# A change to a kernel

A Trainium2 kernel in raw Bass. Each change is traced through the code before it is run; then its result is given, and at the end why.

## The inputs

From the reference program:

~~~python
kernel_name = 'mk_macaron_d1_jaxref_r8_4f74c4'
~~~

The reference program's inputs, by name, type and shape:

~~~text
L0_attn_x: float32 [32, 256, 128]
L0_attn_gamma: float32 [128]
L0_attn_W_qkv: float32 [128, 3072]
L0_attn_W_gates: float32 [128, 16]
L0_attn_b_gates: float32 [16]
L0_attn_W_out: float32 [1024, 128]
L0_ffn_W_r: float32 [128, 128]
L0_ffn_W_k: float32 [128, 128]
L0_ffn_W_v: float32 [128, 128]
L0_ffn_mu_r: float32 [128]
L0_ffn_mu_k: float32 [128]
~~~

## The kernel

This version passes the check below. Parts that the changes do not touch are left out, as marked.

~~~python
import numpy as np
import concourse.bass as bass
from concourse import mybir
from contextlib import ExitStack
TOKENS, DIM, HEADS, HEAD_DIM = 8192, 128, 16, 64
SEQ, WINDOW = 256, 32
GROUP = 512
# ... lines 8 to 14 stand in the diff
C_IDENT, C_EYE, C_MASK, C_BLOCK, C_SEL, C_KEYS, C_END = 0, 128, 160, 416, 544, 560, 688
WORK = [(0, "F"), (0, "out"), (0, "v1"), (0, "k2"),
        (1, "F"), (1, "out"), (1, "r2"), (1, "v2"),
        (2, "F"), (2, "out"), (2, "zT"), (2, "T1"), (2, "G"),
        (3, "F"), (3, "out"), (3, "T2"), (3, "k1"), (3, "r1")]
WORK_BANK = {use: 6 + i % 2 for i, use in enumerate(WORK)}
# ... lines 21 to 32 left out
    after = p[:, None] >= 32
    for k, half in enumerate((j <= q, j >= q, j <= q, (j >= q) & after)):
        c[:, C_KEYS + 32 * k:C_KEYS + 32 * k + 32] = np.where(half, 0.0, NEG)
    return c
def macaron(nc, x_in, gamma, w_qkv, w_gates, b_gates, w_out, w_r, w_k, w_v, mu_r, mu_k, consts, out):
# ... lines 38 to 41 left out
    out_tiles = out.rearrange("b (n p) c -> p (b n) c", p=128)
    ctx = ExitStack()
    with ctx:
        def sb(name, shape, dtype=f32):
            return ctx.enter_context(nc.sbuf_tensor(name, shape, dtype))
        def sem(name):
            return ctx.enter_context(nc.semaphore(name))
        cst = sb("cst", [128, C_END])
        ident = cst[:, C_IDENT:C_IDENT + 128]
        keys_seen = cst[:, C_KEYS:C_KEYS + 128].rearrange("p (f i q) -> p f i q", f=2, i=2)
        sel = cst[:, C_SEL:C_SEL + HEADS].unsqueeze(2).to_broadcast([128, HEADS, WINDOW])
        eye_bf = sb("eye_bf", [128, 32], bf16)
        mask_bf = sb("mask_bf", [128, 2, 128], bf16)
        blocks_r = sb("blocks_r", [128, 128], f32r)
        gam = sb("gam", [128, 1])
        mu = sb("mu", [128, 2])
# ... lines 58 to 60 left out
        fold_vo = sb("fold_vo", [128, HEADS, 128])
        ffn_wT = sb("ffn_wT", [128, 3, 128])
# ... lines 63 to 65 left out
        z_own = [sb(f"z_own{i}", [128, TILES, 2, DIM], f16) for i in range(2)]
        z_prev = [sb(f"z_prev{i}", [128, TILES, 2, DIM], f16) for i in range(2)]
# ... lines 68 to 72 left out
        U = sb("U", [128, HEADS, 4, WINDOW])
        P = [sb(f"P{i}", [128, 2, HQ]) for i in range(2)]
        P_hi = sb("P_hi", [128, 2, HQ], f16)
        P_lo = sb("P_lo", [128, 2, HQ], f16)
        shift_rows = sb("shift_rows", [128, HQ], f32r)
        factor_rows = sb("factor_rows", [128, HQ], f32r)
# ... lines 79 to 87 left out
        stats = sb("stats", [128, 3 * TILES, 6])
        mean_var = sb("mean_var", [128, 3 * TILES, 2])
        ra, rt, nscale, nbias = (sb(n, [128, 3 * TILES]) for n in ("ra", "rt", "nscale", "nbias"))
        y = [sb(f"y{i}", [128, TILES, DIM]) for i in range(2)]
        yT = [sb(f"yT{i}", [128, 2, SEQ + 1]) for i in range(2)]
        xr = [sb(f"xr{i}", [128, GROUP]) for i in range(2)]
        xk = [sb(f"xk{i}", [128, GROUP]) for i in range(2)]
        kact = [sb(f"kact{i}", [128, GROUP]) for i in range(2)]
        tanh_r = [sb(f"tanh_r{i}", [128, GROUP]) for i in range(2)]
        stage = t[1][:, :, :].rearrange("p h n -> p (h n)")
        wqkv_st = stage[:, 0:3072]
# ... lines 99 to 101 left out
        ps = ctx.enter_context(nc.psum_tensor("ps", [128, 8, 512], f32))
        S = ps[:, 0:2, :]
        def prod(i):
            return ps[:, 2 + i, :]
        def work(q, kind):
            return ps[:, WORK_BANK[q, kind], :]
# ... lines 108 to 113 stand in the diff
        s_scores, s_shiftrows, s_shift, s_exp, s_mask = (
            sem(n) for n in ("s_scores", "s_shiftrows", "s_shift", "s_exp", "s_mask"))
        s_frows, s_factor, s_pn, s_phi, s_plo = (sem(n) for n in ("s_frows", "s_factor", "s_pn", "s_phi", "s_plo"))
        s_u, s_uev, s_t, s_tev, s_out, s_outadd = (sem(n) for n in ("s_u", "s_uev", "s_t", "s_tev", "s_out", "s_outadd"))
        s_z, s_zTp, s_zT, s_zsplit, s_zhi, s_zlo, s_zk = (
            sem(n) for n in ("s_z", "s_zTp", "s_zT", "s_zsplit", "s_zhi", "s_zlo", "s_zk"))
        s_gp, s_g, s_gexp, s_stat = (sem(n) for n in ("s_gp", "s_g", "s_gexp", "s_stat"))
        s_y, s_yTp, s_yT, s_diff, s_mix, s_kp, s_relu, s_kact, s_rp, s_th, s_vp, s_gv, s_x = (
# ... lines 122 to 128 stand in the diff
            return 0 <= QUADS * s + q + 1 < QUADS * GROUPS
        def projected(s, q):
            return 0 <= QUADS * s + q - 1 < QUADS * GROUPS
        def heads_of(s, q):
            ahead = 2 if q == 3 else 1
# ... lines 134 to 141 stand in the diff
            return ps[:, bank, :].rearrange("p (j c) -> p j c", c=128)
# ... lines 143 to 155 stand in the diff
                cur = s % 2
                if group(s - 2):
                    sp.wait_ge(s_x[1], g - 1)
                    rows = bass.ds(TILES * (g - 2), TILES)
                    sp.dma_start(out_tiles[:, rows, :], x[:, rows, :]).then_inc(s_store, 16)
                if group(s + 2):
                    sp.wait_ge(s_zlo, g + 3)
                    if group(s):
                        sp.wait_ge(s_u, QUADS * g + QUADS)
                    sp.dma_start(z_own[cur][:, :, :, :], z_parts[:, :, :, :]).then_inc(s_zk, 16)
                    sp.dma_start(z_prev[cur][32:128, :, :, :], z_parts[0:96, :, :, :]).then_inc(s_zk, 16)
# ... lines 167 to 173 stand in the diff
            holder = {}
            def take(bank):
                if holder.get(bank) is not None:
                    pe.wait_ge(*holder[bank])
            def turn(bank, src, done, value, made, freed):
                pe.wait_ge(made, value)
                take(bank)
                for i in range(TILES):
                    op = pe.transpose(ps[:, bank, 128 * i:128 * i + 128], src[:, i, :], ident)
                op.then_inc(done, 1)
                holder[bank] = (freed, value)
            def ffn_k(bank, layer, gg):
                pe.wait_ge(s_mix[layer], gg + 1)
                take(bank)
                mm(ps[:, bank, :], ffn_wT[:, 1, :], xk[layer][:, :], start=True, stop=True).then_inc(s_kp[layer], 1)
                holder[bank] = (s_relu[layer], gg + 1)
# ... lines 190 to 195 left out
            def ffn_r(bank, layer, gg):
                by_tile(bank, xr[layer], ffn_wT[:, 0, :], s_rp[layer])
                holder[bank] = (s_th[layer], gg + 1)
            def ffn_v(bank, layer, gg):
                pe.wait_ge(s_kact[layer], gg + 1)
                by_tile(bank, kact[layer], ffn_wT[:, 2, :], s_vp[layer])
                holder[bank] = (s_gv[layer], gg + 1)
# ... lines 203 to 241 left out
            def folded_vo(hb, banks):
                for bank in banks:
                    take(bank)
                for j in range(4 * hb, 4 * hb + 4):
                    for odd in range(2):
                        i = fold(banks[odd], j, odd, 16, wo)
# ... lines 248 to 253 stand in the diff
                for j in range(3):
                    i = pe.transpose(ps[:, 7, 128 * j:128 * j + 128], ffn_st[:, j, :], ident)
# ... lines 256 to 275 stand in the diff
                        pe.wait_ge(s_foldlo, h // 4 + 2)
                    query_head((4, 5, 2, 3)[h % 4], h, h + 1)
# ... lines 278 to 292 left out
            def slot(g, s, quads):
# ... lines 294 to 336 left out
                def folded_queries(q):
                    ahead, heads = heads_of(s, q)
                    if heads and q == 3:
# ... lines 340 to 367 stand in the diff
                        scores(q)
# ... lines 369 to 386 stand in the diff
                            mm(S[:, i, :], blocks_r[:, :], shift_rows[:, :], start=False, stop=True,
                               skip_group_check=True).then_inc(s_shift, 1)
                    if s >= 0:
# ... lines 390 to 407 stand in the diff
            def turned(bank, layer, gg):
                act.wait_ge(s_yTp[layer], gg + 1)
                act.activation(yT[layer][:, :, 1:], ps[:, bank, :].rearrange("p (b n) -> p b n", b=2),
                               ACT.Copy).then_inc(s_yT[layer], 1)
            def relu(bank, layer, gg):
                act.wait_ge(s_kp[layer], gg + 1)
                act.activation(kact[layer][:, :], ps[:, bank, :], ACT.Relu).then_inc(s_relu[layer], 1)
            def tanh(bank, layer, gg):
                if gg > 0:
                    act.wait_ge(s_x[layer], gg)
                act.wait_ge(s_rp[layer], gg + 1)
                act.activation(tanh_r[layer][:, :], ps[:, bank, :], ACT.Tanh, scale=0.5).then_inc(s_th[layer], 1)
# ... lines 420 to 428 left out
            def scaled_weights(part):
                act.wait_ge(s_wqkv[part], 16)
                rows = wqkv_st[:, 1024 * part:1024 * part + 1024]
                act.activation(rows, rows, ACT.Copy, scale=gam[:, 0:1]).then_inc(s_scaled, 1)
            def weights_out(b):
                act.wait_ge(s_tr, b + 2)
                act.activation(wT_st[:, 4 * b:4 * b + 4, :], fold_bank(b), ACT.Copy,
                               scale=HEAD_DIM ** -0.5 if b < 2 else 1.0).then_inc(s_trc, 1)
# ... lines 437 to 441 left out
            def folded_vo_out(hb, banks):
                act.wait_ge(s_fold, 3 + hb)
# ... lines 444 to 449 stand in the diff
                act.activation(ffn_wT[:, 2, :], ps[:, 7, 256:384], ACT.Copy, scale=0.25).then_inc(s_trc, 1)
                act.wait_ge(s_pad, 1)
# ... lines 452 to 469 stand in the diff
                    query_out((4, 5, 2, 3)[h % 4], 0, h)
                    if h == 2:
                        relu(6, 0, 1)
# ... lines 473 to 476 left out
                    if h == 12:
                        turned_z(6, 1)
                        act.wait_ge(s_mix[0], 2)
                        turned(7, 0, 2)
# ... lines 481 to 509 stand in the diff
                    if q == 2 and group(s + 2):
                        turned_z(WORK_BANK[2, "zT"], g + 2)
                    if q == 2 and group(s + 3):
                        turned(WORK_BANK[2, "T1"], 0, g + 3)
                    if q == 1 and group(s - 2):
                        tanh(WORK_BANK[1, "r2"], 1, g - 2)
                    if q == 3 and group(s - 1):
# ... lines 517 to 534 stand in the diff
                        act.wait_ge(s_zk, 48 * (g + 2))
                        act.activation(z_parts[:, :, 0, :], z[:, :, :], ACT.Copy).then_inc(s_zhi, 1)
                        gate_exp(g + 2)
                    if q == 3 and group(s + 3):
# ... lines 539 to 544 stand in the diff
            def link(op):
                links[0] += 1
                count = links[0]
                op.then_inc(s_link, 1)
                yield
                dve.wait_ge(s_link, count)
            def together(*chains):
                chains = list(chains)
                while chains:
                    chains = [c for c in chains if next(c, "end") != "end"]
# ... lines 555 to 560 left out
            def moments(which, gg, tiles):
                for i in tiles:
                    op = dve.bn_stats(stats[:, TILES * which + i, :], x[:, bass.ds(TILES * gg + i, 1), :])
                return op
# ... lines 565 to 586 left out
            def mix(layer, gg):
                dve.wait_ge(s_diff[layer], gg + 1)
                before = yT[layer][:, :, 0:SEQ]
                diff = xk[layer][:, :].rearrange("p (b n) -> p b n", b=2)
                dve.scalar_tensor_tensor(xr[layer][:, :].rearrange("p (b n) -> p b n", b=2), diff,
                                         mu[:, 0:1], before, ALU.mult, ALU.add)
                dve.scalar_tensor_tensor(diff, diff, mu[:, 1:2], before, ALU.mult, ALU.add).then_inc(s_mix[layer], 1)
            def gated(bank, layer, gg):
                dve.wait_ge(s_th[layer], gg + 1)
                dve.wait_ge(s_vp[layer], gg + 1)
                dve.scalar_tensor_tensor(tanh_r[layer][:, :], tanh_r[layer][:, :], 1.0, ps[:, bank, :], ALU.add,
                                         ALU.mult).then_inc(s_gv[layer], 1)
# ... lines 599 to 602 left out
            def z_split(gg):
                dve.wait_ge(s_zT, gg + 1)
# ... lines 605 to 607 left out
            def gate_sum(bank, gg):
                dve.wait_ge(s_gp, gg + 1)
# ... lines 610 to 615 stand in the diff
                        c = TILES * which + i
# ... lines 617 to 625 stand in the diff
                    dve.tensor_tensor(rows, rows, tanh_r[0][:, :].rearrange("p (n c) -> p n c", c=DIM),
                                      ALU.add).then_inc(s_x[0], 1)
                def fold_low(n):
                    hb, odd = n // 2, n % 2
                    dve.wait_ge(s_foldhi, n + 1)
                    dve.tensor_tensor(fold_heads(fold_qk[1], odd, hb), fold_bank(2 * odd + hb),
                                      fold_heads(fold_qk[0], odd, hb).bitcast(f32), ALU.subtract).then_inc(s_foldlo, 1)
# ... lines 633 to 635 left out
                together(linked(scale_and_bias(0, 4)))
                normalised(0, y[0], 0, s_y[0])
# ... lines 638 to 658 stand in the diff
                together(link(moments(2, 0, range(TILES))))
# ... lines 660 to 673 stand in the diff
                dve.wait_ge(s_wgates, 32)
                dve.tensor_scalar(wg[:, :], wg[:, :], gam[:, 0:1], None, ALU.mult).then_inc(s_wg, 1)
# ... lines 676 to 679 left out
                dve.wait_ge(s_x[0], 2)
# ... lines 681 to 696 left out
            def slot(g, s, quads):
# ... lines 698 to 745 left out
                def sums(q):
# ... lines 747 to 763 left out
                    dve.tensor_tensor(factor_rows[:, :].rearrange("p (h q) -> p h q", q=32), sel,
                                      f_turned[:, :].unsqueeze(1).to_broadcast([128, HEADS, 32]), ALU.mult
                                      ).then_inc(s_frows, 1)
                for q in quads:
                    quad = QUADS * g + q
# ... lines 769 to 778 stand in the diff
                        mix(0, g + 3)
# ... lines 780 to 796 stand in the diff
                    if q == 1 and group(s - 2):
                        gated(WORK_BANK[1, "v2"], 1, g - 2)
# ... lines 799 to 801 left out
                    if q == 2 and group(s + 2):
                        z_split(g + 2)
# ... lines 804 to 809 stand in the diff
                pool.wait_ge(s_yT[layer], gg + 1)
                pool.tensor_tensor(xk[layer][:, :].rearrange("p (b n) -> p b n", b=2), yT[layer][:, :, 1:],
                                   yT[layer][:, :, 0:SEQ], ALU.subtract).then_inc(s_diff[layer], 1)
            def square(layer, gg):
                pool.wait_ge(s_relu[layer], gg + 1)
                pool.tensor_tensor(kact[layer][:, :], kact[layer][:, :], kact[layer][:, :],
                                   ALU.mult).then_inc(s_kact[layer], 1)
            def add(layer, gg):
                pool.wait_ge(s_gv[layer], gg + 1)
                rows = x[:, bass.ds(TILES * gg, TILES), :]
                pool.tensor_tensor(rows, rows, tanh_r[layer][:, :].rearrange("p (n c) -> p n c", c=DIM),
                                   ALU.add).then_inc(s_x[layer], 1)
            def slot(g, s, quads):
# ... lines 823 to 844 left out
            difference(0, 1)
            square(0, 1)
# ... lines 847 to 852 stand in the diff
    import numpy as _np
    import concourse.bacc as _bacc
# ... lines 855 to 866 left out
~~~

## The check

Each version is built for the chip and then run in the instruction-level simulator with its race detector on. The run must end, and the outputs must be finite and agree with the reference within bounds. A version can fail by a data race, a semaphore race, a deadlock, NaN or inf, wrong values, a read of memory that it has not written, or a refusal by the build. The simulator fills memory that was never written with NaN and refuses most reads of bytes that still belong to an earlier tile.

## Change 1, to the kernel above

~~~diff
--- before.py
+++ after.py
@@ -8,7 +8,7 @@
 GROUPS = TOKENS // GROUP
 TILES = GROUP // 128
 QUADS = TILES
-LAST = GROUPS + 1
+LAST = GROUPS - 1
 HQ = HEADS * WINDOW
 EPS = 1e-5
 NEG = -1e30
@@ -108,6 +108,7 @@
         s_ident, s_const, s_ffn_weights, s_mu, s_gam, s_wgates, s_wout = (
             sem(n) for n in ("s_ident", "s_const", "s_ffn_weights", "s_mu", "s_gam", "s_wgates", "s_wout"))
         s_wqkv = [sem(n) for n in ("s_wq", "s_wk", "s_wv")]
+        s_norm1 = sem("s_norm1")
         s_load0, s_load1, s_loadrest = (sem(n) for n in ("s_load0", "s_load1", "s_loadrest"))
         s_pad, s_scaled, s_wg, s_tr, s_trc = (sem(n) for n in ("s_pad", "s_scaled", "s_wg", "s_tr", "s_trc"))
         s_fold, s_foldhi, s_foldlo, s_foldvo = (sem(n) for n in ("s_fold", "s_foldhi", "s_foldlo", "s_foldvo"))
@@ -122,7 +123,12 @@
             [sem(f"{n}{i + 1}") for i in range(2)]
             for n in ("s_y", "s_yTp", "s_yT", "s_diff", "s_mix", "s_kp", "s_relu", "s_kact", "s_rp", "s_th", "s_vp",
                       "s_gv", "s_x"))
+        s_ey, s_eyTp, s_eyT, s_ediff, s_emix, s_ekp, s_ekact, s_erelu, s_erp, s_eth, s_evp, s_egv, s_ex = (
+            sem(n) for n in ("s_ey", "s_eyTp", "s_eyT", "s_ediff", "s_emix", "s_ekp", "s_ekact", "s_erelu", "s_erp",
+                             "s_eth", "s_evp", "s_egv", "s_ex"))
         s_link, s_store = sem("s_link"), sem("s_store")
+        def half(h):
+            return slice(SEQ * h, SEQ * h + SEQ)
         def group(s):
             return 0 <= s < GROUPS
         def scored(s, q):
@@ -134,8 +140,9 @@
             return (ahead, [4 * ((q + 1) % 4) + j for j in range(4)]) if group(s + ahead) else (ahead, [])
         def each_slot(slot):
             slot(-1, -1, (QUADS - 1,))
-            for s in range(LAST + 1):
+            for s in range(GROUPS - 1):
                 slot(s, s, range(QUADS))
+            slot(GROUPS - 1, GROUPS - 1, range(QUADS - 1))
         def fold_heads(dst, odd, hb):
             return dst[:, 8 * hb + odd:8 * hb + odd + 7:2, :]
         def fold_bank(bank):
@@ -143,13 +150,19 @@
         block = ctx.enter_context(nc.Block())
         @block.sync
         def _(sp):
+            def weights_in(part):
+                c = slice(1024 * part, 1024 * part + 1024)
+                sp.dma_start(wqkv_st[:, c], w_qkv[:, c]).then_inc(s_wqkv[part], 16)
             sp.dma_start(x[:, 0:TILES, :], x_tiles[:, 0:TILES, :]).then_inc(s_load0, 16)
             sp.dma_start(cst[:, 0:128], consts[:, 0:128]).then_inc(s_ident, 16)
             sp.dma_start(ffn_st[:, 1, :], w_k).then_inc(s_ffn_weights, 16)
             sp.dma_start(ffn_st[:, 0, :], w_r).then_inc(s_ffn_weights, 16)
             sp.dma_start(ffn_st[:, 2, :], w_v).then_inc(s_ffn_weights, 16)
             sp.dma_start(x[:, TILES:2 * TILES, :], x_tiles[:, TILES:2 * TILES, :]).then_inc(s_load1, 16)
+            weights_in(0)
+            weights_in(1)
             sp.dma_start(cst[:, 128:], consts[:, 128:]).then_inc(s_const, 16)
+            weights_in(2)
             sp.dma_start(wout_st, w_out.rearrange("(j p) c -> p j c", p=128)).then_inc(s_wout, 16)
             sp.dma_start(x[:, 2 * TILES:, :], x_tiles[:, 2 * TILES:, :]).then_inc(s_loadrest, 16)
             def slot(g, s, quads):
@@ -167,7 +180,14 @@
                     sp.dma_start(z_prev[cur][0:32, 1:TILES, :, :], z_parts[96:128, 0:TILES - 1, :, :]).then_inc(s_zk, 16)
             slot(-2, -2, ())
             each_slot(slot)
-            sp.wait_ge(s_store, 16 * GROUPS)
+            rows = slice(TILES * (GROUPS - 2), TILES * (GROUPS - 1))
+            sp.wait_ge(s_x[1], GROUPS - 1)
+            sp.dma_start(out_tiles[:, rows, :], x[:, rows, :]).then_inc(s_store, 16)
+            for h in range(2):
+                rows = slice(TILES * (GROUPS - 1) + 2 * h, TILES * (GROUPS - 1) + 2 * h + 2)
+                sp.wait_ge(s_ex, h + 1)
+                sp.dma_start(out_tiles[:, rows, :], x[:, rows, :]).then_inc(s_store, 16)
+            sp.wait_ge(s_store, 16 * (GROUPS + 1))
         @block.tensor
         def _(pe):
             mm = pe.matmul
@@ -248,6 +268,84 @@
                 i.then_inc(s_fold, 1)
                 for bank in banks:
                     holder[bank] = (s_foldvo, hb + 1)
+            def factor(bank, quad):
+                pe.wait_ge(s_frows, quad + 1)
+                take(bank)
+                mm(ps[:, bank, :], blocks_r[:, :], factor_rows[:, :], start=True, stop=True).then_inc(s_factor, 1)
+                holder[bank] = (s_pn, quad + 1)
+            def output(bank, quad):
+                pe.wait_ge(s_uev, 4 * quad + 4)
+                take(bank)
+                for h in range(HEADS):
+                    op = mm(ps[:, bank, 0:128], U[:, h, :, :].rearrange("p b q -> p (b q)"),
+                            fold_vo[:, h, :], start=(h == 0), stop=(h == HEADS - 1))
+                op.then_inc(s_out, 1)
+                holder[bank] = (s_outadd, quad + 1)
+            def products(quad):
+                gg, q = quad // QUADS, quad % QUADS
+                if q == 0:
+                    pe.wait_ge(s_zk, 48 * (gg + 1))
+                pe.wait_ge(s_phi, quad + 1)
+                for b in range(4):
+                    take(2 + b)
+                sides = (z_own[gg % 2], z_prev[gg % 2])
+                for low in range(2):
+                    for i in range(2):
+                        for b in range(4):
+                            r = slice(32 * b, 32 * b + 32)
+                            mm(prod(b), sides[i][r, q, low, :], P_hi[r, i, :], start=(low == 0 and i == 0), stop=False)
+                pe.wait_ge(s_plo, quad + 1)
+                for i in range(2):
+                    for b in range(4):
+                        r = slice(32 * b, 32 * b + 32)
+                        op = mm(prod(b), sides[i][r, q, 0, :], P_lo[r, i, :], start=False, stop=(i == 1))
+                op.then_inc(s_u, 1)
+                for b in range(4):
+                    holder[2 + b] = (s_uev, 4 * quad + b + 1)
+            def epilogue():
+                last, gg = QUADS * GROUPS - 1, GROUPS - 2
+                def turn_half(bank, h):
+                    pe.wait_ge(s_ey, h + 1)
+                    take(bank)
+                    for i in range(2):
+                        op = pe.transpose(ps[:, bank, 128 * i:128 * i + 128], y[0][:, 2 * h + i, :], ident)
+                    op.then_inc(s_eyTp, 1)
+                    holder[bank] = (s_eyT, h + 1)
+                def k_half(bank, h):
+                    pe.wait_ge(s_emix, 2 * h + 1)
+                    take(bank)
+                    mm(ps[:, bank, 0:SEQ], ffn_wT[:, 1, :], kact[0][:, half(h)], start=True, stop=True).then_inc(s_ekp, 1)
+                    holder[bank] = (s_erelu, h + 1)
+                def by_tile_half(bank, h, src, weights, done, freed):
+                    take(bank)
+                    for i in range(2):
+                        c = slice(SEQ * h + 128 * i, SEQ * h + 128 * i + 128)
+                        op = mm(ps[:, bank, 128 * i:128 * i + 128], src[:, c], weights, start=True, stop=True)
+                    op.then_inc(done, 1)
+                    holder[bank] = (freed, h + 1)
+                def r_half(bank, h):
+                    pe.wait_ge(s_emix, 2 * h + 2)
+                    by_tile_half(bank, h, xr[0], ffn_wT[:, 0, :], s_erp, s_eth)
+                def v_half(bank, h):
+                    pe.wait_ge(s_ekact, h + 1)
+                    by_tile_half(bank, h, kact[0], ffn_wT[:, 2, :], s_evp, s_egv)
+                holder[0] = holder[1] = (s_exp, 2 * last + 2)
+                factor(7, last)
+                turn(0, y[1], s_yTp[1], gg + 1, s_y[1], s_yT[1])
+                output(6, last - 1)
+                turn_half(1, 0)
+                products(last)
+                ffn_k(7, 1, gg)
+                ffn_r(0, 1, gg)
+                output(6, last)
+                k_half(1, 0)
+                r_half(2, 0)
+                ffn_v(3, 1, gg)
+                v_half(4, 0)
+                turn_half(5, 1)
+                k_half(7, 1)
+                r_half(0, 1)
+                v_half(1, 1)
             def prologue():
                 pe.wait_ge(s_ident, 16)
                 pe.wait_ge(s_ffn_weights, 16 * 3)
@@ -256,20 +354,20 @@
                 i.then_inc(s_tr, 1)
                 holder[7] = (s_trc, 1)
                 turn(6, y[0], s_yTp[0], 1, s_y[0], s_yT[0])
+                transposed_weights(0)
                 ffn_k(7, 0, 0)
                 ffn_r(6, 0, 0)
-                transposed_weights(0)
+                transposed_weights(1)
                 ffn_v(7, 0, 0)
-                transposed_weights(1)
-                transposed_weights(2)
                 pe.wait_ge(s_trc, 5)
                 folded_qk(0)
                 folded_qk(1)
                 turn(6, y[0], s_yTp[0], 2, s_y[0], s_yT[0])
+                transposed_weights(2)
+                turn(7, z, s_zTp, 1, s_z, s_zT)
                 pe.wait_ge(s_trc, 7)
                 pe.wait_ge(s_wout, 16)
                 folded_vo(0, (4, 5))
-                turn(7, z, s_zTp, 1, s_z, s_zT)
                 pe.wait_ge(s_zsplit, 1)
                 for h in range(HEADS):
                     if h % 8 == 0:
@@ -340,28 +438,6 @@
                         pe.wait_ge(s_zsplit, g + ahead + 1)
                     for j, h in enumerate(heads):
                         query_head(2 + j, h, HEADS * (g + ahead) + h + 1)
-                def products(q):
-                    quad = QUADS * g + q
-                    if q == 0:
-                        pe.wait_ge(s_zk, 48 * (g + 1))
-                    pe.wait_ge(s_phi, quad + 1)
-                    for b in range(4):
-                        take(2 + b)
-                    sides = (z_own[cur], z_prev[cur])
-                    for low in range(2):
-                        for i in range(2):
-                            for b in range(4):
-                                r = slice(32 * b, 32 * b + 32)
-                                mm(prod(b), sides[i][r, q, low, :], P_hi[r, i, :], start=(low == 0 and i == 0),
-                                   stop=False)
-                    pe.wait_ge(s_plo, quad + 1)
-                    for i in range(2):
-                        for b in range(4):
-                            r = slice(32 * b, 32 * b + 32)
-                            op = mm(prod(b), sides[i][r, q, 0, :], P_lo[r, i, :], start=False, stop=(i == 1))
-                    op.then_inc(s_u, 1)
-                    for b in range(4):
-                        holder[2 + b] = (s_uev, 4 * quad + b + 1)
                 for q in quads:
                     quad = QUADS * g + q
                     if scored(s, q):
@@ -369,18 +445,9 @@
                     if s < 0:
                         folded_queries(q)
                     if group(s):
-                        pe.wait_ge(s_frows, quad + 1)
-                        take(WORK_BANK[q, "F"])
-                        mm(work(q, "F"), blocks_r[:, :], factor_rows[:, :], start=True, stop=True).then_inc(s_factor, 1)
-                        holder[WORK_BANK[q, "F"]] = (s_pn, quad + 1)
+                        factor(WORK_BANK[q, "F"], quad)
                     if projected(s, q):
-                        pe.wait_ge(s_uev, 4 * quad)
-                        take(WORK_BANK[q, "out"])
-                        for h in range(HEADS):
-                            op = mm(work(q, "out")[:, 0:128], U[:, h, :, :].rearrange("p b q -> p (b q)"),
-                                    fold_vo[:, h, :], start=(h == 0), stop=(h == HEADS - 1))
-                        op.then_inc(s_out, 1)
-                        holder[WORK_BANK[q, "out"]] = (s_outadd, quad)
+                        output(WORK_BANK[q, "out"], quad - 1)
                     if scored(s, q):
                         pe.wait_ge(s_shiftrows, quad + 2)
                         for i in range(2):
@@ -390,18 +457,16 @@
                         folded_queries(q)
                     units(q, False)
                     if group(s):
-                        products(q)
+                        products(quad)
                     units(q, True)
             prologue()
             each_slot(slot)
+            epilogue()
         @block.scalar
         def _(act):
             act.dma_start(gam[:, :], gamma.rearrange("(p a) -> p a", a=1)).then_inc(s_gam, 16)
             act.dma_start(mu[:, 0:1], mu_r.rearrange("(p a) -> p a", a=1)).then_inc(s_mu, 16)
             act.dma_start(mu[:, 1:2], mu_k.rearrange("(p a) -> p a", a=1)).then_inc(s_mu, 16)
-            for part in range(3):
-                act.dma_start(wqkv_st[:, 1024 * part:1024 * part + 1024], w_qkv[:, 1024 * part:1024 * part + 1024]
-                              ).then_inc(s_wqkv[part], 16)
             act.dma_start(wg[:, :], w_gates).then_inc(s_wgates, 16)
             act.dma_start(gate_bias[:, :], b_gates.rearrange("(a h) -> a h", a=1).to_broadcast([128, HEADS])
                           ).then_inc(s_wgates, 16)
@@ -444,6 +509,50 @@
                 for odd in range(2):
                     op = act.activation(fold_heads(fold_vo, odd, hb), fold_bank(banks[odd]), ACT.Copy)
                 op.then_inc(s_foldvo, 1)
+            def normalise(call, which, dst, gg, done):
+                act.wait_ge(s_stat, call)
+                for i in range(TILES):
+                    c = TILES * which + i
+                    rows = x[:, bass.ds(TILES * gg + i, 1), :]
+                    op = act.activation(dst[:, i:i + 1, :], rows, ACT.Identity, scale=nscale[:, c:c + 1],
+                                        bias=nbias[:, c:c + 1])
+                op.then_inc(done, 1)
+            def high(quad):
+                act.wait_ge(s_pn, quad + 1)
+                act.activation(P_hi[:, :, :], P[quad % 2][:, :, :], ACT.Copy).then_inc(s_phi, 1)
+            def products_out(quad):
+                act.wait_ge(s_u, quad + 1)
+                for b in range(4):
+                    act.activation(U[:, :, b, :], prod(b).rearrange("p (h q) -> p h q", q=WINDOW),
+                                   ACT.Copy).then_inc(s_uev, 1)
+            def epilogue():
+                last, gg = QUADS * GROUPS - 1, GROUPS - 2
+                def turned_half(bank, h):
+                    act.wait_ge(s_eyTp, h + 1)
+                    act.activation(yT[0][:, h, 1:], ps[:, bank, 0:SEQ], ACT.Copy).then_inc(s_eyT, 1)
+                def relu_half(bank, h):
+                    act.wait_ge(s_ekp, h + 1)
+                    act.activation(kact[0][:, half(h)], ps[:, bank, 0:SEQ], ACT.Relu).then_inc(s_erelu, 1)
+                def square_half(h):
+                    act.wait_ge(s_erelu, h + 1)
+                    act.activation(kact[0][:, half(h)], kact[0][:, half(h)], ACT.Square).then_inc(s_ekact, 1)
+                def tanh_half(bank, h):
+                    act.wait_ge(s_erp, h + 1)
+                    act.activation(tanh_r[0][:, half(h)], ps[:, bank, 0:SEQ], ACT.Tanh, scale=0.5).then_inc(s_eth, 1)
+                normalise(GROUPS, 1, y[1], gg, s_y[1])
+                turned(0, 1, gg)
+                high(last)
+                turned_half(1, 0)
+                products_out(last)
+                relu(7, 1, gg)
+                tanh(0, 1, gg)
+                relu_half(1, 0)
+                square_half(0)
+                tanh_half(2, 0)
+                turned_half(5, 1)
+                relu_half(7, 1)
+                square_half(1)
+                tanh_half(0, 1)
             def prologue():
                 act.wait_ge(s_tr, 1)
                 act.activation(ffn_wT[:, 0:2, :], ps[:, 7, 0:256].rearrange("p (j c) -> p j c", c=128), ACT.Copy)
@@ -452,18 +561,25 @@
                 turned(6, 0, 0)
                 act.wait_ge(s_gam, 16)
                 scaled_weights(0)
-                relu(7, 0, 0)
                 scaled_weights(1)
-                tanh(6, 0, 0)
                 weights_out(0)
                 weights_out(1)
-                scaled_weights(2)
-                for b in range(2, 6):
-                    weights_out(b)
+                relu(7, 0, 0)
+                tanh(6, 0, 0)
+                weights_out(2)
+                weights_out(3)
+                act.wait_ge(s_norm1, 1)
+                for i in range(TILES):
+                    op = act.activation(y[0][:, i:i + 1, :], x[:, TILES + i:TILES + i + 1, :], ACT.Identity,
+                                        scale=nscale[:, TILES + i:TILES + i + 1], bias=nbias[:, TILES + i:TILES + i + 1])
+                op.then_inc(s_y[0], 1)
                 folded_out(0)
                 act.wait_ge(s_mix[0], 1)
                 turned(6, 0, 1)
+                scaled_weights(2)
                 folded_out(1)
+                weights_out(4)
+                weights_out(5)
                 turned_z(7, 0)
                 folded_vo_out(0, (4, 5))
                 for h in range(HEADS):
@@ -481,29 +597,29 @@
                 gate_exp(1)
             def slot(g, s, quads):
                 cur, nxt = s % 2, (s + 1) % 2
-                def normalise(which, dst, gg, done):
-                    act.wait_ge(s_stat, g + 1)
-                    for i in range(TILES):
-                        c = TILES * which + i
-                        rows = x[:, bass.ds(TILES * gg + i, 1), :]
-                        op = act.activation(dst[:, i:i + 1, :], rows, ACT.Identity, scale=nscale[:, c:c + 1],
-                                            bias=nbias[:, c:c + 1])
-                    op.then_inc(done, 1)
+                def masks(q):
+                    act.wait_ge(s_exp, 2 * (QUADS * g + q) + 4)
+                    for i in range(2):
+                        op = act.activation(S[:, i, :].rearrange("p (h n) -> p h n", n=WINDOW),
+                                            keys_seen[:, 1 - q % 2, i, :].unsqueeze(1).to_broadcast(
+                                                [128, HEADS, WINDOW]), ACT.Copy)
+                    op.then_inc(s_mask, 1)
                 for q in quads:
                     quad = QUADS * g + q
                     if q == 2 and group(s + 2):
-                        normalise(2, z, g + 2, s_z)
+                        normalise(g + 1, 2, z, g + 2, s_z)
                     if q == 2 and group(s + 3):
-                        normalise(0, y[0], g + 3, s_y[0])
+                        normalise(g + 1, 0, y[0], g + 3, s_y[0])
                     if q == 3 and group(s - 1):
-                        normalise(1, y[1], g - 1, s_y[1])
+                        normalise(g + 1, 1, y[1], g - 1, s_y[1])
                     if group(s):
-                        act.wait_ge(s_pn, quad + 1)
-                        act.activation(P_hi[:, :, :], P[q % 2][:, :, :], ACT.Copy).then_inc(s_phi, 1)
+                        high(quad)
                     if scored(s, q):
                         for i in range(2):
                             act.wait_ge(s_shift, 2 * quad + 3 + i)
                             act.activation(P[(q + 1) % 2][:, i, :], S[:, i, :], ACT.Exp).then_inc(s_exp, 1)
+                    if s < 0:
+                        masks(q)
                     ahead, heads = heads_of(s, q)
                     for j, h in enumerate(heads):
                         query_out(2 + j, g + ahead, h)
@@ -517,18 +633,10 @@
                         turned(WORK_BANK[3, "T2"], 1, g - 1)
                     if q == 3 and group(s + 3):
                         relu(WORK_BANK[3, "k1"], 0, g + 3)
-                    if scored(s, q) and scored(s, q + 1):
-                        act.wait_ge(s_exp, 2 * quad + 4)
-                        for i in range(2):
-                            op = act.activation(S[:, i, :].rearrange("p (h n) -> p h n", n=WINDOW),
-                                                keys_seen[:, 1 - q % 2, i, :].unsqueeze(1).to_broadcast(
-                                                    [128, HEADS, WINDOW]), ACT.Copy)
-                        op.then_inc(s_mask, 1)
+                    if s >= 0 and scored(s, q) and scored(s, q + 1):
+                        masks(q)
                     if group(s):
-                        act.wait_ge(s_u, quad + 1)
-                        for b in range(4):
-                            act.activation(U[:, :, b, :], prod(b).rearrange("p (h q) -> p h q", q=WINDOW),
-                                           ACT.Copy).then_inc(s_uev, 1)
+                        products_out(quad)
                     if q == 0 and group(s - 2):
                         relu(WORK_BANK[0, "k2"], 1, g - 2)
                     if q == 2 and group(s + 2):
@@ -539,6 +647,7 @@
                         tanh(WORK_BANK[3, "r1"], 0, g + 3)
             prologue()
             each_slot(slot)
+            epilogue()
         @block.vector
         def _(dve):
             links = [0]
@@ -610,6 +719,75 @@
                 dve.tensor_tensor(gate[gg % 2][:, :, :], ps[:, bank, 0:64].rearrange("p (a h) -> p a h", h=HEADS),
                                   gate_bias[:, :].unsqueeze(1).to_broadcast([128, TILES, HEADS]),
                                   ALU.add).then_inc(s_g, 1)
+            def linked(chain):
+                op = yield from chain
+                yield from link(op)
+            def by_factor(bank, quad):
+                dve.wait_ge(s_factor, quad + 1)
+                dve.tensor_tensor(P[quad % 2][:, :, :], P[quad % 2][:, :, :],
+                                  ps[:, bank, :].unsqueeze(1).to_broadcast([128, 2, HQ]), ALU.mult).then_inc(s_pn, 1)
+            def low(quad):
+                dve.wait_ge(s_phi, quad + 1)
+                dve.tensor_tensor(P_lo[:, :, :], P[quad % 2][:, :, :], P_hi[:, :, :], ALU.subtract).then_inc(s_plo, 1)
+            def output_sum(bank, quad):
+                dve.wait_ge(s_out, quad + 1)
+                dve.tensor_tensor(x[:, bass.ds(quad, 1), :], x[:, bass.ds(quad, 1), :],
+                                  ps[:, bank, 0:128].unsqueeze(1), ALU.add).then_inc(s_outadd, 1)
+            def last_statistics(h):
+                dve.wait_ge(s_outadd, TILES * (GROUPS - 1) + 2 * h + 2)
+                yield from link(moments(0, GROUPS - 1, (2 * h, 2 * h + 1)))
+                for i in (2 * h, 2 * h + 1):
+                    op = dve.bn_aggr(mean_var[:, i, :], stats[:, i, :])
+                yield from link(op)
+                yield from linked(scale_and_bias(2 * h, 2 * h + 2))
+            def epilogue():
+                last, gg = QUADS * GROUPS - 1, GROUPS - 2
+                def normalised_half(h):
+                    for i in (2 * h, 2 * h + 1):
+                        op = dve.tensor_scalar(y[0][:, i, :], x[:, TILES * (GROUPS - 1) + i, :], nscale[:, i:i + 1],
+                                               nbias[:, i:i + 1], ALU.mult, ALU.add)
+                    op.then_inc(s_ey, 1)
+                def mix_half(h):
+                    dve.wait_ge(s_eyT, h + 1)
+                    before = yT[0][:, h, 0:SEQ]
+                    dve.tensor_tensor(xk[0][:, half(h)], yT[0][:, h, 1:], before, ALU.subtract).then_inc(s_ediff, 1)
+                    dve.wait_ge(s_ediff, h + 1)
+                    for dst, m in ((kact[0], 1), (xr[0], 0)):
+                        dve.scalar_tensor_tensor(dst[:, half(h)], xk[0][:, half(h)], mu[:, m:m + 1], before,
+                                                 ALU.mult, ALU.add).then_inc(s_emix, 1)
+                def gated_half(bank, h):
+                    dve.wait_ge(s_eth, h + 1)
+                    dve.wait_ge(s_evp, h + 1)
+                    dve.scalar_tensor_tensor(tanh_r[0][:, half(h)], tanh_r[0][:, half(h)], 1.0, ps[:, bank, 0:SEQ],
+                                             ALU.add, ALU.mult).then_inc(s_egv, 1)
+                def add_half(h):
+                    dve.wait_ge(s_egv, h + 1)
+                    first = TILES * (GROUPS - 1) + 2 * h
+                    rows = x[:, first:first + 2, :]
+                    dve.tensor_tensor(rows, rows, tanh_r[0][:, half(h)].rearrange("p (n c) -> p n c", c=DIM),
+                                      ALU.add).then_inc(s_ex, 1)
+                by_factor(7, last)
+                normalised_half(0)
+                dve.wait_ge(s_yT[1], gg + 1)
+                dve.tensor_tensor(xk[1][:, :].rearrange("p (b n) -> p b n", b=2), yT[1][:, :, 1:],
+                                  yT[1][:, :, 0:SEQ], ALU.subtract).then_inc(s_diff[1], 1)
+                low(last)
+                mix(1, gg)
+                output_sum(6, last - 1)
+                mix_half(0)
+                output_sum(6, last)
+                together(last_statistics(1))
+                normalised_half(1)
+                gated(3, 1, gg)
+                dve.wait_ge(s_gv[1], gg + 1)
+                rows = x[:, TILES * gg:TILES * gg + TILES, :]
+                dve.tensor_tensor(rows, rows, tanh_r[1][:, :].rearrange("p (n c) -> p n c", c=DIM),
+                                  ALU.add).then_inc(s_x[1], 1)
+                mix_half(1)
+                gated_half(4, 0)
+                add_half(0)
+                gated_half(1, 1)
+                add_half(1)
             def prologue():
                 def normalised(which, dst, gg, done):
                     for i in range(TILES):
@@ -617,9 +795,9 @@
                         op = dve.tensor_scalar(dst[:, i, :], x[:, TILES * gg + i, :], nscale[:, c:c + 1],
                                                nbias[:, c:c + 1], ALU.mult, ALU.add)
                     op.then_inc(done, 1)
-                def linked(chain):
+                def signal(chain, done):
                     op = yield from chain
-                    yield from link(op)
+                    op.then_inc(done, 1)
                 def add(gg):
                     dve.wait_ge(s_gv[0], gg + 1)
                     rows = x[:, TILES * gg:TILES * gg + TILES, :]
@@ -638,21 +816,17 @@
                 dve.wait_ge(s_load1, 16)
                 together(link(moments(1, 1, range(TILES))))
                 together(link(aggregates(1)))
-                second = linked(scale_and_bias(4, 8))
-                for _ in range(4):
-                    next(second)
+                second = scale_and_bias(4, 8)
                 dve.wait_ge(s_yT[0], 1)
                 dve.tensor_tensor(xk[0][:, :].rearrange("p (b n) -> p b n", b=2), yT[0][:, :, 1:],
                                   yT[0][:, :, 0:SEQ], ALU.subtract).then_inc(s_diff[0], 1)
                 dve.wait_ge(s_mu, 32)
                 mix(0, 0)
-                together(second)
+                for _ in range(7):
+                    next(second)
                 dve.wait_ge(s_relu[0], 1)
                 dve.tensor_tensor(kact[0][:, :], kact[0][:, :], kact[0][:, :], ALU.mult).then_inc(s_kact[0], 1)
-                dve.wait_ge(s_const, 16)
-                dve.tensor_copy(eye_bf[:, :], cst[:, C_EYE:C_EYE + 32])
-                dve.tensor_copy(mask_bf[:, :, :], cst[:, C_MASK:C_MASK + 256].rearrange("p (k n) -> p k n", k=2))
-                dve.tensor_copy(blocks_r[:, :], cst[:, C_BLOCK:C_BLOCK + 128])
+                together(signal(second, s_norm1))
                 gated(7, 0, 0)
                 add(0)
                 dve.wait_ge(s_x[0], 1)
@@ -660,14 +834,16 @@
                 together(link(aggregates(2)))
                 together(linked(scale_and_bias(8, 12)))
                 normalised(2, z, 0, s_z)
-                dve.wait_ge(s_yTp[0], 1)
-                normalised(1, y[0], 1, s_y[0])
                 fold_low(0)
                 fold_low(1)
+                dve.wait_ge(s_const, 16)
+                dve.tensor_copy(eye_bf[:, :], cst[:, C_EYE:C_EYE + 32])
+                dve.tensor_copy(mask_bf[:, :, :], cst[:, C_MASK:C_MASK + 256].rearrange("p (k n) -> p k n", k=2))
+                dve.tensor_copy(blocks_r[:, :], cst[:, C_BLOCK:C_BLOCK + 128])
                 z_split(0)
+                mix(0, 1)
                 fold_low(2)
                 fold_low(3)
-                mix(0, 1)
                 dve.wait_ge(s_z, 1)
                 dve.tensor_copy(z_parts[:, :, 0, :], z[:, :, :]).then_inc(s_zhi, 1)
                 dve.wait_ge(s_gam, 16)
@@ -769,10 +945,7 @@
                     if scored(s, q):
                         together(maxima(q))
                     if group(s):
-                        dve.wait_ge(s_factor, quad + 1)
-                        dve.tensor_tensor(P[q % 2][:, :, :], P[q % 2][:, :, :],
-                                          work(q, "F").unsqueeze(1).to_broadcast([128, 2, HQ]), ALU.mult
-                                          ).then_inc(s_pn, 1)
+                        by_factor(WORK_BANK[q, "F"], quad)
                     if q == 0 and group(s - 2):
                         mix(1, g - 2)
                     if q == 3 and group(s + 3):
@@ -780,17 +953,16 @@
                     if q == 0:
                         first_moments()
                     if group(s):
-                        dve.wait_ge(s_phi, quad + 1)
-                        dve.tensor_tensor(P_lo[:, :, :], P[q % 2][:, :, :], P_hi[:, :, :], ALU.subtract
-                                          ).then_inc(s_plo, 1)
+                        low(quad)
                     if q == 3 and group(s + 2):
                         z_low(g + 2)
                     if projected(s, q):
-                        tile = TILES * g + (q - 1)
-                        dve.wait_ge(s_out, quad)
-                        dve.tensor_tensor(x[:, bass.ds(tile, 1), :], x[:, bass.ds(tile, 1), :],
-                                          work(q, "out")[:, 0:128].unsqueeze(1), ALU.add).then_inc(s_outadd, 1)
-                    beside = statistics() if q == 1 else iter(())
+                        output_sum(WORK_BANK[q, "out"], quad - 1)
+                    beside = iter(())
+                    if q == 1:
+                        beside = statistics()
+                    if (s, q) == (GROUPS - 1, 2):
+                        beside = last_statistics(0)
                     if scored(s, q):
                         for _ in sums(q):
                             next(beside, None)
@@ -804,6 +976,7 @@
                         gate_sum(WORK_BANK[2, "G"], g + 2)
             prologue()
             each_slot(slot)
+            epilogue()
         @block.gpsimd
         def _(pool):
             def difference(layer, gg):
@@ -847,6 +1020,7 @@
             pool.wait_ge(s_kp[0], 2)
             difference(0, 2)
             each_slot(slot)
+            square(1, GROUPS - 2)
 _INS = ['L0_attn_x', 'L0_attn_gamma', 'L0_attn_W_qkv', 'L0_attn_W_gates', 'L0_attn_b_gates', 'L0_attn_W_out',
         'L0_ffn_W_r', 'L0_ffn_W_k', 'L0_ffn_W_v', 'L0_ffn_mu_r', 'L0_ffn_mu_k']
 def kernel(**inputs):
~~~

### Trace

1. Hunks in order.
 - `LAST` becomes 15, and `s_norm1`, thirteen `s_e*` semaphores and `half` are added.
 - `each_slot` runs -1, 0..14, then slot 15 with q 0..2.
 - SP takes the `w_qkv` loads and adds tail stores.
 - PE gains `factor`, `output`, `products(quad)` and `epilogue` (all eight banks); its prologue is reordered.
 - ACT gains `normalise(call, ...)`, `high`, `products_out`, `epilogue`; its prologue is reordered and it writes group 1's `y[0]`; `masks` moves ahead of `query_out` for s < 0.
 - DVE gains matching helpers, `last_statistics` and an epilogue; constant copies and `mix(0, 1)` move.
 - Pool adds `square(1, GROUPS - 2)`.

2. Which work vanished with slots 15 q=3, 16 and 17? The last scoring is at slot 15 q=2 (quad 63), since `scored(15, 3)` gives 64, out of range. Lost are: factor, products and output of quad 63; output of quad 62; the second feed-forward of groups 14 and 15; stores of groups 14 and 15. The epilogues name each of these. Pool's lost layer-1 difference for group 14 is done by DVE, and its add too; its square is the new Pool line. Nothing named is missing.

3. Stores: slots 2..15 store groups 0..13, 14 increments of 16. The tail adds one for group 14 and two halves, so 17 × 16 = `16 * (GROUPS + 1)`. `s_x[1]` >= 15 needs Pool's 14 adds plus DVE's one. Agrees.

4. Can two engines' increments on one semaphore satisfy the same wait? `s_diff[1]`: Pool makes 14, and DVE passed `mix(1, 13)`'s wait for 14 before adding the 15th. `s_x[1]`: DVE's add follows `gated(3, 1, 14)`, which waits `s_th[1]` >= 15, and ACT's `tanh` waited `s_x[1]` >= 14 first. `s_y[0]`: DVE makes the first; ACT's prologue one comes after `turned(6, 0, 0)`, hence after the transpose that consumed it. All ordered.

5. PE prologue against ACT's, for a cycle.
 - `transposed_weights(0)` needs scaled weights, which ACT makes before its first `weights_out`.
 - `ffn_k` and `ffn_r` precede `transposed_weights(1)`; ACT has `relu`, `tanh`, then `weights_out(2)`, the same order.
 - `ffn_v` needs DVE's square, which needs only `relu`.
 - `s_trc` >= 5 is 1 + 4 `weights_out`, all before ACT's `s_norm1` wait; DVE signals `s_norm1` just after the square.
 - `turn(6, ..., 2)` needs ACT's `s_y[0]` increment, given before `folded_out(0)`.
 - `transposed_weights(2)` needs `scaled_weights(2)`, placed after `turned(6, 0, 1)`; PE has already issued that turn.
 - `turned_z` and `s_trc` >= 7 follow. No cycle.

6. Do the moved DVE copies still precede use? `eye_bf`, `mask_bf` and `blocks_r` are written before `z_split(0)`, and PE's query heads follow `s_zsplit` >= 1. The Trainium skill calls the VectorE queue strict FIFO, so that signal comes behind the copies. `mix(0, 1)` needs Pool's `difference(0, 1)`, fed by `turned(6, 0, 1)`, which precedes `turned_z`. Bank 3 still awaits `fold_low(3)` when head 3 wants it; the old order also had `z_split` ahead of `fold_low(3)`, and the holder lines in `folded_qk` are left out.

7. `for _ in range(7): next(second)` would raise if `scale_and_bias` yields fewer than seven times. That generator is left out; no printed line shows it short. `signal` then attaches `s_norm1` to its returned operation.

8. `masks(3)` at s = -1 waits `s_exp` >= 2*(-1)+4 = 2, met by the two exponentials just before it. It needs nothing from `query_out`.

9. Epilogue banks. Slot 15 q=2 leaves bank 6 under (`s_pn`, 63) and bank 7 under (`s_outadd`, 62). `factor(7, 63)` and `output(6, 62)` take those. Banks 0 and 1 get (`s_exp`, 128): 64 scored quads × 2 = 128, and no mask follows because `scored(15, 3)` is false. Banks 2..5 hold `s_uev` 253..256 after `products(63)`; `r_half(2, 0)`, `ffn_v(3)`, `v_half(4, 0)`, `turn_half(5, 1)` take them. Second-half reuse: 7 after (`s_relu[1]`, 15), 0 after (`s_th[1]`, 15), 1 after (`s_erelu`, 1). Every reader is covered, so no PSUM collision.

10. Epilogue waits as a schedule. DVE: `by_factor`, half-0 normalise, then `s_yT[1]` >= 15, given by ACT after PE's `turn(0)`, itself only behind factor. `low` waits ACT's `high`, next on ACT. `output_sum(62)` meets an output PE issued before products. `mix_half(0)` waits `s_eyT` 1, made by ACT before `products_out`. `output(6, 63)` wants `s_uev` 256 and `s_outadd` 63, both available. `s_ey` 2 follows `output_sum(63)` and the statistics; PE reaches `turn_half(5, 1)` after `v_half(4, 0)`, which needs only ACT's square. DVE's `gated(3)` precedes `mix_half(1)`; both inputs are issued earlier. It ends.

11. Half-buffer aliasing: `mix_half` writes the k mix into `kact[0]` and the r mix into `xr[0]`, using `mu` columns 1 and 0 as `mix` does. `relu_half` overwrites `kact[0]` only after `s_ekp`; `square_half` waits `s_erelu`; `v_half` waits `s_ekact`. `s_emix` thresholds 1, 2, 3, 4 match kact then xr per half. `yT[0]` column 0 is untouched, so the padding stays. Layer 0's last group finished before, through the `s_x[0]` chain.

12. `last_statistics(0)` waits `s_outadd` >= 62; slot 15 q=2 has just issued the 62nd. It is stepped inside `sums(2)`; the draining line lies in 799 to 801, left out. The old slot 16 q=1 had statistics without scoring, so a drain not depending on `sums` must exist, although its exact condition is unseen. `last_statistics(1)` waits 64 and is drained by `together`.

13. `normalise(GROUPS, 1, y[1], 14, ...)` waits `s_stat` 16, from slot 15 q=1 statistics. Tile 59 was added at slot 15 q=0, before them. Values are right.

14. Operands: ACT's `Square` and `Identity` act on SBUF fp32, and GpSimd touches no PSUM; matmul outputs of 256 columns fit one bank. No large buffer is added.

15. Forecast: a pass. The riskiest new access is the epilogue's reuse of banks 0 and 1, closed by `holder[0] = holder[1] = (s_exp, 2 * last + 2)`. Doubt remains only over left-out lines: the yield count and the drain.

Verdict before the run: it passes the check (chance of passing: 80 in 100).

### Result

The version passed the check. It also gave the right result on a Trainium2 chip.

## Why change 1 passed

A near version failed with a data race:

~~~text
RaceCondition: Single-core race (core 0)
WRITE(nscale) without proper synchronization with prior op READ(nscale) which is Activation instruction #1153, but this WRITE is only synchronized with Activation instructions through #1148.
Prior Instruction I-8153 : ACT Activation wait:S[s_stat]>=16 out=[dt.float32@y1_set:[[512, 128], [1, 128]]] in=[dt.float32@x_set+7168:[[8192, 128], [1, 128]], dt.float32@nbias_set+4:[[12, 128], [1, 1]], dt.float32@nscale_set+4:[[12, 128], [1, 1]], 0] func=ActivationFunctionType.Identity 
[cut]
~~~

From that version to this one (the hunks that bear on the fault; 13 others are left out):

~~~diff
--- before.py
+++ after.py
@@ -721,16 +736,15 @@
             def last_statistics(h):
                 dve.wait_ge(s_outadd, TILES * (GROUPS - 1) + 2 * h + 2)
-                yield from link(moments(1, GROUPS - 1, (2 * h, 2 * h + 1)))
+                yield from link(moments(0, GROUPS - 1, (2 * h, 2 * h + 1)))
                 for i in (2 * h, 2 * h + 1):
-                    op = dve.bn_aggr(mean_var[:, TILES + i, :], stats[:, TILES + i, :])
+                    op = dve.bn_aggr(mean_var[:, i, :], stats[:, i, :])
                 yield from link(op)
-                yield from linked(scale_and_bias(TILES + 2 * h, TILES + 2 * h + 2))
+                yield from linked(scale_and_bias(2 * h, 2 * h + 2))
             def epilogue():
                 last, gg = QUADS * GROUPS - 1, GROUPS - 2
                 def normalised_half(h):
                     for i in (2 * h, 2 * h + 1):
-                        c = TILES + i
-                        op = dve.tensor_scalar(y[0][:, i, :], x[:, TILES * (GROUPS - 1) + i, :], nscale[:, c:c + 1],
-                                               nbias[:, c:c + 1], ALU.mult, ALU.add)
+                        op = dve.tensor_scalar(y[0][:, i, :], x[:, TILES * (GROUPS - 1) + i, :], nscale[:, i:i + 1],
+                                               nbias[:, i:i + 1], ALU.mult, ALU.add)
                     op.then_inc(s_ey, 1)
                 def mix_half(h):
~~~

The place where this could most easily break is the scale and bias table `nscale`/`nbias`, which the new `last_statistics` rewrites while ScalarE is still reading it.

In the near version `last_statistics(0)` used `scale_and_bias(TILES + 2 * h, TILES + 2 * h + 2)`, that is columns 4 and 5. The message names the reader: an ACT Identity with `wait:S[s_stat]>=16`, input `x_set+7168` (7168 / 128 = tile 56, first of group 14), output `y1_set`, scalar `nscale_set+4`. That is `normalise(GROUPS, 1, y[1], gg, s_y[1])`, column 4. The wait at the head of `last_statistics(0)`, `s_outadd` >= 62, is on Vector's own signal and orders nothing on ACT; the message finds the write synchronized with ACT only through #1148, short of the read, #1153. Its wait on `s_yT[1]` >= 15, which would cover those reads, comes later, in its epilogue. The message does not print the writer in full; `last_statistics(0)` follows from column 4 and that order.

Here the lines read `moments(0, ...)` and `scale_and_bias(2 * h, 2 * h + 2)`: columns 0 to 3. Their last ACT reader is `normalise(g + 1, 0, y[0], g + 3, s_y[0])` for group 15, at slot 12. Vector's `mix(0, g + 3)` there waits for `s_diff[0]` 16, which follows `s_yT[0]`, the transposes and `s_y[0]`, so those reads are done.

The deciding rule, from the message and code: a rewrite must be ordered after the other engine's reads.

The trace in hindsight. The forecast was right. Its reasons were the bank holders (step 9) and the epilogue's wait order (step 10), both of which recount correctly. The trace did not test the risk that the near version shows: step 12 counted the waits of `last_statistics(0)` and step 13 the inputs of `normalise(GROUPS, 1, ...)`, but neither compared the `nscale` columns that one writes and the other reads. Steps 6, 7 and 12 rested on left-out lines (the fold holders, the yield count of `scale_and_bias`, the drain of `beside`). The run settles the last two doubts: the prologue built, and the output came out right.

To carry over. When a tail step recomputes statistics into a shared table, list the columns it writes and find the wait that puts the other engine's last read of those same columns before the write.
